# A change to a kernel

A Trainium2 kernel in raw Bass. Each change is traced through the code before it is run; then its result is given, and at the end why.

## The inputs

From the reference program:

~~~python
kernel_name = 'mk_adj_resnorm_d4_adj_r2_e2d566'
~~~

The reference program's inputs, by name, type and shape:

~~~text
x: float32 [4096, 128]
adj: float32 [4096, 4096]
L0_gnn_W_in: float32 [128, 128]
L0_gnn_W_out: float32 [128, 128]
L1_gnn_t: float32 [1]
L1_gnn_alpha: float32 [1]
L1_gnn_W: float32 [128, 128]
L1_gnn_b: float32 [128]
L2_gnn_W0: float32 [3, 128, 128]
L2_gnn_b0: float32 [128]
L2_gnn_W1: float32 [3, 128, 128]
L2_gnn_b1: float32 [128]
L3_gnn_beta1: float32 [1]
L3_gnn_beta2: float32 [1]
~~~

## The kernel

This version passes the check below. Parts that the changes do not touch are left out, as marked.

~~~python
import concourse.bass as bass
from concourse import mybir
from contextlib import ExitStack
def build_gnn_stack(nc, x, adj, w_in, w_out, alpha, w1t, b1, w2a, b2a, w2b, b2b, beta1, beta2, out):
    fp32 = mybir.dt.float32
    fp32r = mybir.dt.float32r
    ALU = mybir.AluOpType
    ACT = mybir.ActivationFunctionType
    AX = mybir.AxisListType
    P = 128
    N, D = x.shape
    NT = N // P
    Q = 32
    NA = P // Q
    RANGE = N // NA
    CH = 512
# ... lines 17 to 28 stand in the diff
    EPS = 1e-5
    NEG = -1e9
# ... lines 31 to 36 stand in the diff
    ELU_PASSES = [3, 5]
    FOLD_PASSES = [0, 1, 2, 3, 4]
    def nth(passes, p, k):
        return NCH * passes.index(p) + k
    ctx = ExitStack()
    with ctx:
        def sb(name, shape, dt=fp32):
            return ctx.enter_context(nc.sbuf_tensor(name, shape, dt))
        def sem(name):
            return ctx.enter_context(nc.semaphore(name))
        sc = sb("sc", [P, 3])
        ident = sb("ident", [P, P])
        mhalf = sb("mhalf", [P, TPC])
        stats = sb("stats", [P, TPC, 6])
        mv = sb("mv", [P, TPC, 2])
        var_s = sb("var_s", [P, TPC])
# ... lines 53 to 72 stand in the diff
            w1_s = sb_a("w1_s", [P, D])
            w2_s = sb_a("w2_s", [P, 2, 3, D])
            b1_s = sb_a("b1_s", [P, D])
# ... lines 76 to 83 left out
            inv_c = sb_a("inv_c", [P, NT // 2])
# ... lines 85 to 98 left out
        q_h = sb("q_h", [P, 2, P], fp32r)
        q_l = sb("q_l", [P, 2, P], fp32r)
        mx = sb("mx", [P, 2, 4])
# ... lines 102 to 107 stand in the diff
        psum = ctx.enter_context(nc.psum_tensor("psum", [P, 8, CH], fp32))
        tflat = tring[:, :, :, :].rearrange("p a b c -> p (a b c)")
        out_s = tflat[:, 0:OC]
# ... lines 111 to 116 stand in the diff
        x_in = sem("x_in")
        ident_ready = sem("ident_ready")
# ... lines 119 to 122 left out
        o_mm = sem("o_mm")
        o_res = sem("o_res")
# ... lines 125 to 131 stand in the diff
        y_used = sem("y_used")
        post = sem("post")
        elu_in = sem("elu_in")
        elu_out = sem("elu_out")
        var_ready = sem("var_ready")
        rstd_ready = sem("rstd_ready")
        ss_ready = sem("ss_ready")
        rn_ready = sem("rn_ready")
        ys_ready = sem("ys_ready")
        ns_ready = sem("ns_ready")
        xn_copied = sem("xn_copied")
        folded = sem("folded")
# ... lines 144 to 147 left out
        a_loaded = [[sem(f"a_loaded{i}_{q}") for q in range(4)] for i in range(FR)]
# ... lines 149 to 172 left out
        hns_ready = sem("hns_ready")
        hx_ready = sem("hx_ready")
# ... lines 175 to 181 stand in the diff
        out_done = sem("out_done")
        out_free = sem("out_free")
        def pairs(eng, body):
            body(0, 0)
            body(1, 1)
            with eng.Fori(1, NCH // 2) as m:
                body(m * 2, 0)
                body(m * 2 + 1, 1)
        def before(passes, p, k):
            whole = NCH * len([q for q in passes if q < p])
            return whole + k if p in passes else whole
        def wait_apart(eng, semaphore, value):
            eng.wait_ge(semaphore, value)
            eng.sem_inc(carried, 1)
        def wait_some(eng, semaphore, value):
            if not (isinstance(value, int) and value <= 0):
                eng.wait_ge(semaphore, value)
# ... lines 199 to 212 left out
        def row(ap):
            return ap.rearrange("p a d -> p (a d)")
        class Steps:
            def __init__(self, eng, semaphore, base):
                self.eng, self.semaphore, self.base, self.n = eng, semaphore, base, 0
            def inc(self, instruction):
                instruction.then_inc(self.semaphore, 1)
                self.n += 1
# ... lines 221 to 224 left out
        def _(sp):
            for sweep in range(2):
                for n in range(NO):
                    sp.wait_ge(o_pe, sweep * NO + n + 1)
                    sp.wait_ge(o_act, sweep * (OT * NO) + OT * (n + 1))
                    sp.wait_ge(o_dve, sweep * NO + n + 1)
                    src = adj[n * OT * P:(n + 1) * OT * P, sweep * OC:(sweep + 1) * OC]
                    sp.dma_start(ring[:, n % FR, :].rearrange("p (t c) -> p t c", t=OT),
                                 src.rearrange("(t p) c -> p t c", p=P)).then_inc(loaded[n % FR], 16)
            sp.wait_ge(o_pe, 2 * NO + FR)
# ... lines 235 to 249 stand in the diff
                    sp.wait_ge(hk_stored, 16 * (NT // 2))
                    sp.dma_start(xt[:, :], hk_d).then_inc(h_loaded[0], 16)
                    sp.wait_ge(h_stored, 16 * (NT // 2))
                    sp.dma_start(xn[:, :, :], h_d.rearrange("(t p) d -> p t d", p=P)).then_inc(h_loaded[1], 16)
                with sp.Fori(0, NT // 4) as g:
                    for tt in range(4):
                        for q in range(4):
                            wait_apart(sp, tp_done, g * 32 + (8 * NT * layer + 8 * tt + 2 * q + 2))
# ... lines 258 to 260 left out
        N_CONSTS = 11
        LOADS_O = 2 * NO // FR * 16
# ... lines 263 to 269 stand in the diff
            pe.sem_inc(tp_done, 8 * FR)
            pe.wait_ge(consts, 16 * N_CONSTS)
            pe.wait_ge(x_in, 16 * (1 + NA))
            pe.wait_ge(ident_ready, 4)
            with pe.Fori(0, 2) as sweep:
                pe.wait_ge(o_res, sweep + 1)
                for n in range(NO):
                    pe.wait_ge(loaded[n % FR], sweep * (LOADS_O // 2) + 16 * (n // FR + 1))
# ... lines 278 to 284 stand in the diff
                pe.wait_ge(o_copied, sweep * 2 + 2)
                for t in range(NT // 2):
                    nc.tensor.matmul(psum[:, t // TPC, t % TPC * D:(t % TPC + 1) * D],
                                     out_s[:, t * P:(t + 1) * P], w_out_s[:, :], start=True, stop=True)
                for t in range(NT // 2):
                    last = nc.tensor.matmul(psum[:, 4, t:t + 1], col_s[:, t * P:(t + 1) * P], ones[:, :],
# ... lines 291 to 306 stand in the diff
                    if p in AGG_DVE:
                        pe.wait_ge(agg_dve, nth(AGG_DVE, p, 0) + k + 1)
                    pe.wait_ge(y_used, NCH * p + k + 1)
# ... lines 310 to 322 left out
                            last = nc.tensor.matmul(o, agg_s[:, cut], w[:, 2, :], start=False, stop=True)
                    last.then_inc(y_ready, 1)
# ... lines 325 to 339 stand in the diff
                    for u in range(NU):
                        multiply(k, parity, u)
                        if u == 1 and not first:
                            rows(k - 1)
                    if not first:
                        columns(k - 1)
# ... lines 346 to 413 left out
        POST_STEPS = {"in": 2, "l1": 3, "cheb1": 0, "cheb2": 1, "cheb2f": 6}
        H_STEPS = (3, 6)
        @block.vector
# ... lines 417 to 423 stand in the diff
            ve.wait_ge(x_in, 16 * (1 + NA))
            ve.wait_ge(consts, 16 * N_CONSTS)
            deg_c = psum[:, 4, 0:NT // 2]
            with ve.Fori(0, 2) as sweep:
                steps = Steps(ve, dve_step, sweep * SWEEP_STEPS)
                acc = psum[:, 4:8, :].rearrange("p b c -> p (b c)")
                for n in range(NO):
                    ve.wait_ge(loaded[n % FR], sweep * (LOADS_O // 2) + 16 * (n // FR + 1))
# ... lines 432 to 440 left out
                    ve.sem_inc(o_dve, 1)
# ... lines 442 to 450 left out
                steps.inc(nc.vector.reciprocal(inv_c[:, :], tmp_b[:, half]))
                steps.wait()
                for t in range(NT // 2):
# ... lines 454 to 460 stand in the diff
            ve.wait_ge(o_res, 3)
            deg = rowp[:, 0, :]
            steps.inc(nc.vector.tensor_tensor(deg, rowp[:, 0, :], rowp[:, 1, :], ALU.add))
# ... lines 464 to 485 left out
            def moments(steps, src, tiles):
# ... lines 487 to 490 left out
                for t in range(tiles):
                    last = nc.vector.bn_aggr(mv[:, t, :], stats[:, t, :])
# ... lines 493 to 509 stand in the diff
                    ve.wait_ge(xt_done, before(X_PASSES, p, 0) + 1)
                    cut = bass.ds(k * CH, CH)
                    if kind == "l1":
                        ve.wait_ge(agg_act, k + (NCH * p + 1))
# ... lines 514 to 541 stand in the diff
                        if kind == "in":
                            for t in range(TPC):
                                tile = bass.ds(k * TPC + t, 1)
# ... lines 545 to 550 left out
                        elif kind == "l1":
                            for t in range(TPC):
                                tile = bass.ds(k * TPC + t, 1)
                                last = nc.vector.scalar_tensor_tensor(
                                    rs[:, t, :], psum[:, 2, t * D:(t + 1) * D], inv_1[:, tile], b1_s[:, :],
# ... lines 556 to 570 stand in the diff
                                last = nc.vector.tensor_tensor(rs[:, t, :], psum[:, 2, t * D:(t + 1) * D],
                                                               b2_s[:, (p - 3) // 2, :], ALU.add)
                            last.then_inc(y_used, 1)
                            ve.wait_ge(y_used, seen)
                            if p == 5:
                                wait_some(ve, x_ready, before(X_PASSES, p, k))
                            nc.vector.tensor_scalar(ns[:, :, :], rs[:, :, :], 0.0, None, ALU.min).then_inc(elu_in, 1)
                            ve.wait_ge(elu_in, k + (before(ELU_PASSES, p, 0) + 1))
                            steps.inc(nc.vector.tensor_scalar(rs[:, :, :], rs[:, :, :], 0.0, None, ALU.max))
                    elif stage == 1:
                        if kind in ("in", "l1"):
                            ys_free(k)
                            layernorm(k, before(LN_PASSES, p, 0), rs)
                        elif kind == "cheb2":
# ... lines 585 to 607 stand in the diff
                        steps.wait()
                        nc.vector.tensor_scalar(ss[:, :], ss[:, :], NORM_MIN2, None, ALU.max).then_inc(ss_ready, 1)
                    elif stage == 3:
# ... lines 611 to 634 stand in the diff
            for layer in range(2):
                R0 = NT * layer
                G0 = NT // 2 * layer
                def mask(g, tt, q):
                    ve.wait_ge(a_loaded[tt][q], g * 16 + 16 * (NT // 4 * layer + 1))
                    part = ring[:, tt, q * 2 * CH:(q + 1) * 2 * CH]
                    nc.vector.tensor_scalar(part, part, 0.0, NEG, ALU.is_le, ALU.mult).then_inc(masked, 1)
                def query_low(g, tt):
                    ve.wait_ge(qh_ready, g * 4 + (R0 + tt + 1))
                    nc.vector.tensor_tensor(q_l[:, tt % 2, :], q_f[:, 1, :], q_h[:, tt % 2, :].bitcast(fp32),
                                            ALU.subtract).then_inc(ql_ready, 1)
                def values_low(part):
                    ve.wait_ge(v_high, 2 * layer + part + 1)
                    half = slice(part * (NT // 2), (part + 1) * (NT // 2))
                    nc.vector.tensor_tensor(v_l[:, half, :], xn[:, half, :], v_h[:, half, :].bitcast(fp32),
                                            ALU.subtract).then_inc(v_split, 1)
# ... lines 651 to 700 left out
                def step(g, tt, scores, back, ends):
# ... lines 702 to 704 left out
                    for q in range(4):
                        if scores:
                            wait_apart(ve, s_ready, g * 16 + (4 * (R0 + tt) + q + 1))
                            b = 2 * (q % 2)
                            part = ring[:, tt, q * 2 * CH:(q + 1) * 2 * CH]
# ... lines 710 to 734 left out
                for part in range(4):
                    cut = slice(part * (N // 4), (part + 1) * (N // 4))
                    ve.wait_ge(k_high, 4 * layer + part + 1)
# ... lines 738 to 744 left out
        @block.scalar
        def _(act):
# ... lines 747 to 755 stand in the diff
            act.dma_start(w1_s[:, :], w1t).then_inc(consts, 16)
            act.dma_start(w2_s[:, 0], w2a.rearrange("j d e -> d j e")).then_inc(consts, 16)
            act.dma_start(w2_s[:, 1], w2b.rearrange("j d e -> d j e")).then_inc(consts, 16)
            act.dma_start(b1_s[:, :], b1.partition_broadcast(P)).then_inc(consts, 16)
            act.dma_start(b2_s[:, 0], b2a.partition_broadcast(P)).then_inc(consts, 16)
            act.dma_start(b2_s[:, 1], b2b.partition_broadcast(P)).then_inc(consts, 16)
# ... lines 762 to 767 stand in the diff
                    tile = ring[:, n % FR, :].rearrange("p (t c) -> p t c", t=OT)
                    for t in range(OT):
                        act.wait_ge(o_act, sweep * (OT * NO) + (OT * (FR + n) + t))
# ... lines 771 to 774 left out
                act.wait_ge(o_pe, sweep * NO + (NO + FR))
                nc.scalar.activation(out_s, psum[:, 0:4, :].rearrange("p b c -> p (b c)"), ACT.Copy)\
                  .then_inc(o_copied, 1)
                act.wait_ge(o_dve, sweep * NO + (NO + FR))
# ... lines 779 to 785 stand in the diff
                    act.wait_ge(y_ready, k + (NCH * p + 1))
                    if kind in ("cheb2", "cheb2f"):
                        act.wait_ge(xt_done, before(X_PASSES, p, 0) + 1)
                        nc.scalar.activation(st0[:, :], xt[:, cut], ACT.Copy)
# ... lines 790 to 796 stand in the diff
                    elif kind == "in":
                        nc.scalar.activation(agg_s[:, :], psum[:, parity, :], ACT.Copy).then_inc(agg_act, 1)
                    else:
                        wait_some(act, agg_act, NCH * p)
                        nc.scalar.activation(t1t[:, cut], psum[:, parity, :], ACT.Copy)
                        nc.scalar.activation(agg_s[:, :], psum[:, parity, :], ACT.Copy).then_inc(agg_act, 1)
                def elu(k):
                    if p in ELU_PASSES:
                        act.wait_ge(elu_in, k + (before(ELU_PASSES, p, 0) + 1))
                        nc.scalar.activation(ns[:, :, :], ns[:, :, :], ACT.Exp).then_inc(elu_out, 1)
                def columns(k):
# ... lines 808 to 822 stand in the diff
                if layer == 1:
                    act.wait_ge(h_loaded[0], 16)
                for part in range(4):
                    cut = slice(part * (N // 4), (part + 1) * (N // 4))
                    nc.scalar.activation(k_h[:, cut], xt[:, cut], ACT.Copy).then_inc(k_high, 1)
                def query_high(g, tt):
                    act.wait_ge(q_made, g * 4 + (R0 + tt + 1))
                    nc.scalar.activation(q_h[:, tt % 2, :], q_f[:, 1, :], ACT.Copy).then_inc(qh_ready, 1)
                def step(g, tt, scores, back, ends):
# ... lines 832 to 834 left out
                    for w in range(8):
                        if exp and w % 2 == 0:
# ... lines 837 to 840 left out
                            part = ring[:, slot, q * 2 * CH:(q + 1) * 2 * CH]
# ... lines 842 to 853 left out
                    if ends and tt % 2 == 0:
                        act.wait_ge(pv_done, G + (G0 + 1))
                        act.wait_ge(ot_ready, G + (G0 + 1))
                        nc.scalar.activation(o_s[:, :], psum[:, 6, 0:PT2], ACT.Copy).then_inc(o_staged, 1)
                    if ends and tt % 2 and layer == 0:
                        act.wait_ge(hk_free, G + 1)
                        act.wait_ge(hx_ready, G + 1)
                        nc.scalar.activation(hk[:, :], psum[:, 7, PT2:2 * PT2], ACT.Copy).then_inc(hk_ready, 1)
# ... lines 862 to 864 left out
                for part in range(2):
                    half = slice(part * (NT // 2), (part + 1) * (NT // 2))
                    nc.scalar.activation(v_h[:, half, :], xn[:, half, :], ACT.Copy).then_inc(v_high, 1)
                attention(act, step)
        @block.gpsimd
        def _(pool):
            nc.gpsimd.memset(ones[:, :], 1.0).then_inc(ident_ready, 1)
            nc.gpsimd.memset(mhalf[:, :], -0.5).then_inc(ident_ready, 1)
            nc.gpsimd.memset(ident[:, :], 0.0).then_inc(ident_ready, 1)
            pool.wait_ge(ident_ready, 3)
            nc.gpsimd.affine_select(out=ident[:, :], in_=ident[:, :], compare_op=ALU.not_equal, fill=1.0,
# ... lines 876 to 905 stand in the diff
                    if not (layer == 0 and isinstance(g, int) and g * 4 + tt == 0):
                        pool.wait_ge(ql_ready, g * 4 + (R0 + tt))
                    cut = bass.ds(g * (4 * P) + tt * P, P)
                    nc.gpsimd.tensor_tensor(q_f[:, 0, :], k_h[:, cut].bitcast(fp32), k_l[:, cut].bitcast(fp32),
                                            ALU.add).then_inc(q_raw, 1)
# ... lines 911 to 915 left out
                def step(g, tt, scores, back, ends):
# ... lines 917 to 919 left out
                    if ends and tt % 2 and layer == 0:
# ... lines 921 to 924 left out
                        nc.gpsimd.tensor_tensor(rn[:, 0:2], ss[:, 0:2], mhalf[:, 0:2], ALU.pow).then_inc(hrn_ready, 1)
# ... lines 926 to 954 left out
def kernel(**inputs):
# ... lines 956 to 961 left out
    for name in _INS:
# ... lines 963 to 967 left out
        args.append(nc.dram_tensor(f"in_{name}_dram", a.shape, mybir.dt.from_np(a.dtype),
                                   kind="ExternalInput").ap())
# ... lines 970 to 973 left out
~~~

## The check

Each version is built for the chip and then run in the instruction-level simulator with its race detector on. The run must end, and the outputs must be finite and agree with the reference within bounds. A version can fail by a data race, a semaphore race, a deadlock, NaN or inf, wrong values, a read of memory that it has not written, or a refusal by the build. The simulator fills memory that was never written with NaN and refuses most reads of bytes that still belong to an earlier tile. The race detector takes semaphore waits and drains, with what follows from them, as order. Queue order serves between TensorE's matmuls and transposes, except in the row-tile case below; on another engine it does not order a compute instruction's write after an earlier compute instruction's read, whatever the distance. It also counts as data races, when nothing orders them, two engines on one PSUM bank and 32-partition quadrant, reads included; two matmuls from different row tiles of one tiling mode into one bank and quadrant; and two Pool instructions in which different Q7 cores both read or both write the same 16 partitions, the cores being counted from each operand's start partition. A wait on an engine's compute instruction covers its earlier compute instructions. Most reads of SBUF or PSUM bytes last written under another tensor's name are refused, padding included.

## Change 1, to the kernel above

~~~diff
--- before.py
+++ after.py
@@ -17,12 +17,16 @@
     NCH = N // CH
     TPC = CH // P
     GR = CH // Q
-    NQ = 4
-    QC = RANGE // NQ
-    NU = 2 * NQ
-    SETS = QC // Q // 2
+    NU = 8
+    QC = RANGE // NU
+    SETS = QC // Q
+    TILE = SETS * CH
+    ORDER = (0, 2, 1, 4, 3, 6, 5, 7)
+    LR = 4
+    SR = 4
+    HR = 2
+    WR = 2
     FR = 4
-    TR = 4
     OC = N // 2
     OT = 2
     NO = NT // OT
@@ -31,6 +35,7 @@
     LEAK = 0.3
     NORM_MIN2 = 1e-24
     KINDS = ["in", "l1", "cheb1", "cheb2", "cheb1", "cheb2f"]
+    RES_PASSES = [1, 5]
     AGG_DVE = [1, 3, 5]
     X_PASSES = [0, 1, 3, 5]
     LN_PASSES = [0, 1, 5]
@@ -53,20 +58,28 @@
         rstd = sb("rstd", [P, TPC])
         ss = sb("ss", [P, TPC])
         rn = sb("rn", [P, TPC])
-        ring = sb("ring", [P, FR, GR * QC])
+        with nc.sbuf_tensor("ring", [P, FR, N], fp32) as ring:
+            pass
+        load_ring = sb("load_ring", [P, LR, TILE])
+        high_ring = sb("high_ring", [P, HR, SETS, CH], fp32r)
+        whole_ring = sb("whole_ring", [P, WR, SETS, CH])
         with ExitStack() as passes_ctx:
             def sb_a(name, shape, dt=fp32):
                 return passes_ctx.enter_context(nc.sbuf_tensor(name, shape, dt))
-            xn = sb_a("xn", [P, NT, D])
             xt = sb_a("xt", [P, N])
-            tring = sb_a("tring", [P, TR, SETS, CH])
-            xf = sb_a("xf", [P, 2, NT, D])
             t1t = sb_a("t1t", [P, N])
+            with nc.sbuf_tensor("tring", [P, SR, SETS, CH], fp32) as tring:
+                pass
+            low_ring = sb_a("low_ring", [P, SR, SETS, CH], fp32r)
+            with nc.sbuf_tensor("xf32", [P, 2, 2, NA, 6, D], fp32) as xf32:
+                pass
+            xf = sb_a("xf", [P, 2, 2, NA, 6, D], fp32r)
             agg_s = sb_a("agg_s", [P, CH])
             st0 = sb_a("st0", [P, CH])
             st1 = sb_a("st1", [P, CH])
             rs = sb_a("rs", [P, TPC, D])
-            ys = sb_a("ys", [P, TPC, D])
+            ys = sb_a("ys", [P, 8, D], fp32r)
+            xr = sb_a("xr", [P, 2, TPC, D])
             ns = sb_a("ns", [P, TPC, D])
             w_in_s = sb_a("w_in_s", [P, D])
             w_out_s = sb_a("w_out_s", [P, D])
@@ -102,6 +115,8 @@
         nmx = sb("nmx", [P, 4])
         esum = sb("esum", [P, NT, 4])
         rsum = sb("rsum", [P, 2])
+        x1_d = nc.dram_tensor("x1_d", [N, D], fp32, kind="Internal").ap()
+        x2_d = nc.dram_tensor("x2_d", [N, D], fp32, kind="Internal").ap()
         x3_d = nc.dram_tensor("x3_d", [N, D], fp32, kind="Internal").ap()
         h_d = nc.dram_tensor("h_d", [N, D], fp32, kind="Internal").ap()
         hk_d = nc.dram_tensor("hk_d", [P, N], fp32, kind="Internal").ap()
@@ -111,6 +126,24 @@
         col_s = tflat[:, OC:2 * OC]
         junk = tflat[:, 2 * OC:3 * OC]
         res = t1t[:, :].rearrange("p (t d) -> p t d", d=D)
+        x0 = xt[:, :].rearrange("p (t d) -> p t d", d=D)
+        xn = res
+        x_folded = xf32[:, 1].rearrange("p k s j d -> p (k s j) d")[:, 0:NT, :]
+        def split_tile(u):
+            return tring[:, u // 2 % SR]
+        def low_tile(u):
+            return low_ring[:, u // 2 % SR]
+        def high_tile(u):
+            return high_ring[:, u // 2 % HR]
+        def whole_tile(u):
+            return whole_ring[:, u // 2 % WR]
+        ROW_SLOT = (6, 2, 7, 5)
+        PART_SLOT = (0, 2, 3, 5)
+        ys32 = ys[:, :, :].bitcast(fp32)
+        ys_even = ys32[:, 6:8, :]
+        ys_odd = ys32[:, 2:6:3, :]
+        ys_high_part = ys[:, 0:4:3, :]
+        ys_low_part = ys[:, 1:5:3, :]
         loaded = [sem(f"loaded{i}") for i in range(FR)]
         consts = sem("consts")
         carried = sem("carried")
@@ -125,7 +158,16 @@
         dve_step = sem("dve_step")
         pool_step = sem("pool_step")
         transposed = sem("transposed")
+        high_made = sem("high_made")
+        low_made = sem("low_made")
         mm_done = sem("mm_done")
+        x_high = sem("x_high")
+        x_split = sem("x_split")
+        xr_in = [sem("xr_in0"), sem("xr_in1")]
+        xr_used = sem("xr_used")
+        ys_high = sem("ys_high")
+        ys_low = sem("ys_low")
+        x_stored = sem("x_stored")
         agg_act = sem("agg_act")
         agg_dve = sem("agg_dve")
         y_ready = sem("y_ready")
@@ -175,7 +217,6 @@
         hk_ready = sem("hk_ready")
         hk_stored = sem("hk_stored")
         hk_free = sem("hk_free")
-        x3_stored = sem("x3_stored")
         x3_loaded = sem("x3_loaded")
         h_loaded = [sem("hk_loaded"), sem("hv_loaded")]
         out_ready = sem("out_ready")
@@ -235,15 +276,23 @@
             sp.wait_ge(o_act, OT * (2 * NO + FR))
             sp.wait_ge(o_dve, 2 * NO + FR)
             for p in range(6):
-                with sp.Fori(0, NCH) as k:
-                    for h in range(NQ):
-                        wait_apart(sp, transposed, k * (2 * NQ) + (2 * NQ * NCH * p + 2 * h + 2))
-                        for a in range(NA):
-                            c0 = RANGE * a + QC * h
-                            src = adj[bass.ds(k * CH, CH), c0:c0 + QC]
-                            dst = ring[Q * a:Q * (a + 1), h, :].rearrange("p (g c) -> p g c", c=QC)
-                            sp.dma_start(dst, src.rearrange("(g q) c -> q g c", q=Q)).then_inc(loaded[h], 16)
-            sp.wait_ge(transposed, 2 * NQ * NCH * 6 + 2 * FR)
+                with sp.Fori(0, NCH // 2) as m:
+                    for kk in range(2):
+                        for i in range(NU):
+                            wait_apart(sp, transposed, m * (2 * NU) + (NU * (NCH * p + kk) + i + 1))
+                            for a in range(NA):
+                                c0 = RANGE * a + QC * ORDER[i]
+                                src = adj[bass.ds(m * (2 * CH) + kk * CH, CH), c0:c0 + QC]
+                                dst = load_ring[Q * a:Q * (a + 1), i % LR, :].rearrange("p (g c) -> p g c", c=QC)
+                                sp.dma_start(dst, src.rearrange("(g q) c -> q g c", q=Q))\
+                                  .then_inc(loaded[i % LR], 16)
+                        if p in RES_PASSES:
+                            sp.wait_ge(x_stored, 32 * NCH * (RES_PASSES.index(p) + 1))
+                            wait_apart(sp, xr_used, m * 2 + (nth(RES_PASSES, p, kk) + 1))
+                            x_d = x1_d if p == 1 else x2_d
+                            sp.dma_start(xr[:, kk], x_d[bass.ds(m * (2 * CH) + kk * CH, CH), :]
+                                         .rearrange("(t p) d -> p t d", p=P)).then_inc(xr_in[kk], 16)
+            sp.wait_ge(mm_done, NU * NCH * 6 + NU)
             for layer in range(2):
                 if layer == 1:
                     sp.wait_ge(pv_done, NT // 2)
@@ -263,7 +312,7 @@
         @block.tensor
         def _(pe):
             pe.sem_inc(o_pe, FR)
-            pe.sem_inc(mm_done, TR)
+            pe.sem_inc(mm_done, NU)
             pe.sem_inc(y_ready, 1)
             pe.sem_inc(o_mm, 1)
             pe.sem_inc(ot_ready, 1)
@@ -278,7 +327,7 @@
                     tile = ring[:, n % FR, :].rearrange("p (t c) -> p t c", t=OT)
                     for t in range(OT):
                         for c in range(OC // CH):
-                            last = nc.tensor.matmul(psum[:, c, :], xn[:, n * OT + t, :],
+                            last = nc.tensor.matmul(psum[:, c, :], x0[:, n * OT + t, :],
                                                     tile[:, t, c * CH:(c + 1) * CH],
                                                     start=(n + t == 0), stop=(n == NO - 1 and t == OT - 1))
                     last.then_inc(o_pe, 1)
@@ -291,16 +340,31 @@
                                             start=True, stop=True)
                 last.then_inc(o_mm, 1)
             pe.wait_ge(o_res, 3)
+            pe.wait_ge(x_split, 4)
             for p in range(6):
                 kind = KINDS[p]
                 if p > 0:
                     pe.wait_ge(folded, 16 * NA * NCH * p)
                 def multiply(k, parity, u):
-                    pe.wait_ge(transposed, NU * NCH * p + k * NU + u + 1 + 2 * FR)
+                    kk, t = divmod(u, TPC)
+                    if u % 2 == 0:
+                        pe.wait_ge(low_made, k * (NU // 2) + (NU // 2 * NCH * p + u // 2 + 1))
+                        high, low = high_tile(u), low_tile(u)
+                    else:
+                        pe.wait_ge(transposed, k * NU + (NU * NCH * p + ORDER.index(u) + 1 + LR))
+                        whole = whole_tile(u)
                     for s in range(SETS):
-                        b = u * SETS + s
-                        last = nc.tensor.matmul(psum[:, parity, :], xf[:, p % 2, b, :], tring[:, u % TR, s, :],
-                                                start=(b == 0), stop=(b == NT - 1))
+                        part = PART_SLOT[t]
+                        x_part = xf[:, p % 2, kk, s, part, :]
+                        start, stop = u + s == 0, (u == NU - 1 and s == SETS - 1)
+                        if u % 2 == 0:
+                            nc.tensor.matmul(psum[:, parity, :], x_part, high[:, s, :], start=start, stop=stop)
+                            nc.tensor.matmul(psum[:, parity, :], x_part, low[:, s, :], start=False, stop=stop)
+                            last = nc.tensor.matmul(psum[:, parity, :], xf[:, p % 2, kk, s, part + 1, :],
+                                                    high[:, s, :], start=False, stop=stop)
+                        else:
+                            last = nc.tensor.matmul(psum[:, parity, :], xf32[:, p % 2, kk, s, part, :], whole[:, s, :],
+                                                    start=start, stop=stop)
                     last.then_inc(mm_done, 1)
                 def rows(k):
                     pe.wait_ge(agg_act, NCH * p + k + 1)
@@ -325,15 +389,14 @@
                 def columns(k):
                     if p not in X_PASSES:
                         return
-                    src = ys
                     if p == 5:
-                        src = ns
                         pe.wait_ge(ns_ready, k + 1)
                     else:
                         pe.wait_ge(ys_ready, NCH * p + k + 1)
                     pe.wait_ge(xt_done, before(X_PASSES, p, k) + 1)
                     for t in range(TPC):
-                        last = nc.tensor.transpose(psum[:, 3, t * P:(t + 1) * P], src[:, t, :], ident[:, :])
+                        src = ns[:, t, :] if p == 5 else ys32[:, ROW_SLOT[t], :]
+                        last = nc.tensor.transpose(psum[:, 3, t * P:(t + 1) * P], src, ident[:, :])
                     last.then_inc(x_ready, 1)
                 def chunk(k, parity):
                     first = isinstance(k, int) and k == 0
@@ -417,7 +480,8 @@
         def _(ve):
             ve.sem_inc(o_dve, FR)
             ve.sem_inc(o_res, 1)
-            ve.sem_inc(transposed, 2 * FR)
+            ve.sem_inc(transposed, LR)
+            ve.sem_inc(xr_used, 2)
             ve.sem_inc(y_used, 1)
             ve.sem_inc(s_masked, 2)
             ve.sem_inc(ev_low, 2)
@@ -454,7 +518,7 @@
                     node_tile = bass.ds(sweep * (NT // 2) + t, 1)
                     last = nc.vector.scalar_tensor_tensor(
                         row(res[:, node_tile, :]), psum[:, t // TPC, t % TPC * D:(t % TPC + 1) * D],
-                        inv_c[:, t:t + 1], row(xn[:, node_tile, :]), ALU.mult, ALU.add)
+                        inv_c[:, t:t + 1], row(x0[:, node_tile, :]), ALU.mult, ALU.add)
                 last.then_inc(o_res, 1)
             steps = Steps(ve, dve_step, 2 * SWEEP_STEPS)
             ve.wait_ge(o_act, OT * (2 * NO + FR))
@@ -493,17 +557,16 @@
                 steps.inc(last)
                 steps.wait()
                 nc.vector.tensor_scalar(var_s[:, 0:tiles], mv[:, 0:tiles, 1], EPS, None, ALU.add).then_inc(var_ready, 1)
-            post_base = 0
-            for p in range(6):
+            def transpose(p, k, i):
+                u = ORDER[i]
+                ve.wait_ge(loaded[i % LR], k * (32 * NA) + (LOADS_O + 16 * NA * (2 * NCH * p + i // LR + 1)))
+                back = NU if u % 2 == 0 else 2 * WR
+                ve.wait_ge(mm_done, k * NU + (NU * NCH * p + u + 1 - back + NU))
+                dst = split_tile(u) if u % 2 == 0 else whole_tile(u)
+                src = load_ring[:, i % LR, :].rearrange("p (g b q) -> p g b q", g=GR, q=Q)
+                nc.vector.transpose(dst.rearrange("p b (g q) -> p g b q", q=Q), src).then_inc(transposed, 1)
+            def pass_steps(p, post_base):
                 kind = KINDS[p]
-                def transpose(k, u):
-                    if u % 2 == 0:
-                        ve.wait_ge(loaded[u // 2], LOADS_O + 16 * NA * (NCH * p + 1) + k * (16 * NA))
-                    ve.wait_ge(mm_done, NU * NCH * p + k * NU + u + 1)
-                    src = ring[:, u // 2, :].rearrange("p (g b q) -> p g b q", g=GR, q=Q)
-                    src = src[:, :, u % 2 * SETS:(u % 2 + 1) * SETS, :]
-                    dst = tring[:, u % TR].rearrange("p b (g q) -> p g b q", q=Q)
-                    nc.vector.transpose(dst, src).then_inc(transposed, 1)
                 def aggregate(k, parity):
                     if p not in AGG_DVE:
                         return
@@ -514,28 +577,34 @@
                         ins = nc.vector.scalar_tensor_tensor(agg_s[:, :], xt[:, cut], om_a[:, :], agg_s[:, :],
                                                              ALU.mult, ALU.add)
                     else:
-                        ve.wait_ge(mm_done, k * NU + (NU * (NCH * p + 1) + TR))
+                        ve.wait_ge(mm_done, k * NU + (NU * (NCH * p + 2)))
                         ve.wait_ge(y_ready, k + (NCH * p + 1))
                         ins = nc.vector.scalar_tensor_tensor(agg_s[:, :], psum[:, parity, :], 2.0, xt[:, cut],
                                                              ALU.mult, ALU.subtract)
                     ins.then_inc(agg_dve, 1)
                 def ys_free(k):
-                    wait_some(ve, xn_copied, before(LN_PASSES, p, k))
+                    wait_some(ve, x_stored, before(LN_PASSES, p, k) * 32)
+                    if p == 5:
+                        wait_some(ve, xn_copied, k)
                     wait_some(ve, folded, before(FOLD_PASSES, p, k) * (16 * NA))
                     wait_some(ve, x_ready, before(X_PASSES, p, k))
-                    if p == 5:
-                        wait_some(ve, x3_stored, k * 16)
                 def layernorm(k, p_index, src):
                     ve.wait_ge(rstd_ready, k + (p_index + 1))
                     for t in range(TPC):
-                        last = nc.vector.tensor_scalar(ys[:, t, :], src[:, t, :], mv[:, t, 0:1], rstd[:, t:t + 1],
-                                                       ALU.subtract, ALU.mult)
+                        last = nc.vector.tensor_scalar(ys32[:, ROW_SLOT[t], :], src[:, t, :], mv[:, t, 0:1],
+                                                       rstd[:, t:t + 1], ALU.subtract, ALU.mult)
                     last.then_inc(ys_ready, 1)
-                def epilogue(k, stage):
+                    high_part(k)
+                def high_part(k):
+                    if p in FOLD_PASSES:
+                        ve.wait_ge(ys_ready, k + (NCH * p + 1))
+                        nc.vector.tensor_copy(ys_high_part, ys_even).then_inc(ys_high, 1)
+                def residual(k, parity):
+                    ve.wait_ge(xr_in[parity], k * 8 + (16 - 8 * parity + 8 * NCH * RES_PASSES.index(p)))
+                def epilogue(k, parity, stage):
                     if stage == 0:
                         state[0] = Steps(ve, post, k * POST_STEPS[kind] + post_base)
                     steps = state[0]
-                    chunk = bass.ds(k * TPC, TPC)
                     seen = k + (NCH * p + 2)
                     if stage == 0:
                         ve.wait_ge(y_ready, seen)
@@ -556,15 +625,18 @@
                                     ALU.mult, ALU.add)
                             last.then_inc(y_used, 1)
                             ve.wait_ge(y_used, seen)
+                            residual(k, parity)
                             steps.inc(nc.vector.scalar_tensor_tensor(rs[:, :, :], rs[:, :, :], 0.0,
-                                                                     xn[:, chunk, :], ALU.max, ALU.add))
+                                                                     xr[:, parity], ALU.max, ALU.add))
                             steps.wait()
+                            ve.sem_inc(xr_used, 1)
                             moments(steps, rs, TPC)
                         elif kind == "cheb1":
                             ys_free(k)
-                            nc.vector.tensor_copy(ys[:, :, :].rearrange("p t d -> p (t d)"), psum[:, 2, :])\
-                              .then_inc(ys_ready, 1)
-                            ve.wait_ge(ys_ready, k + (NCH * p + 1))
+                            y = psum[:, 2, :].rearrange("p (t d) -> p t d", d=D)
+                            nc.vector.tensor_copy(ys_even, y[:, 0:4:2, :])
+                            nc.vector.tensor_copy(ys_odd, y[:, 1:4:2, :]).then_inc(ys_ready, 1)
+                            high_part(k)
                             ve.sem_inc(y_used, 1)
                         else:
                             for t in range(TPC):
@@ -585,23 +657,29 @@
                             ys_free(k)
                             steps.wait()
                             ve.wait_ge(elu_out, k + (before(ELU_PASSES, p, 0) + 1))
-                            nc.vector.scalar_tensor_tensor(ys[:, :, :], ns[:, :, :], -1.0, rs[:, :, :],
+                            nc.vector.scalar_tensor_tensor(ys_even, ns[:, 0:4:2, :], -1.0, rs[:, 0:4:2, :],
+                                                           ALU.add, ALU.add)
+                            nc.vector.scalar_tensor_tensor(ys_odd, ns[:, 1:4:2, :], -1.0, rs[:, 1:4:2, :],
                                                            ALU.add, ALU.add).then_inc(ys_ready, 1)
+                            high_part(k)
                         elif kind == "cheb2f":
                             steps.wait()
                             ve.wait_ge(elu_out, k + (before(ELU_PASSES, p, 0) + 1))
                             steps.inc(nc.vector.scalar_tensor_tensor(rs[:, :, :], ns[:, :, :], -1.0, rs[:, :, :],
                                                                      ALU.add, ALU.add))
                             steps.wait()
-                            steps.inc(nc.vector.tensor_tensor(rs[:, :, :], rs[:, :, :], xn[:, chunk, :], ALU.add))
+                            residual(k, parity)
+                            steps.inc(nc.vector.tensor_tensor(rs[:, :, :], rs[:, :, :], xr[:, parity], ALU.add))
                             steps.wait()
+                            ve.sem_inc(xr_used, 1)
                             moments(steps, rs, TPC)
                     elif stage == 2 and kind == "cheb2f":
                         ys_free(k)
                         layernorm(k, before(LN_PASSES, p, 0), rs)
                         ve.wait_ge(ys_ready, k + (NCH * p + 1))
                         for t in range(TPC):
-                            last = nc.vector.tensor_tensor_reduce(out=rs[:, t, :], in0=ys[:, t, :], in1=ys[:, t, :],
+                            last = nc.vector.tensor_tensor_reduce(out=rs[:, t, :], in0=ys32[:, ROW_SLOT[t], :],
+                                                                  in1=ys32[:, ROW_SLOT[t], :],
                                                                   scale=1.0, scalar=0.0, op0=ALU.mult, op1=ALU.add,
                                                                   accum_out=ss[:, t:t + 1])
                         steps.inc(last)
@@ -611,24 +689,42 @@
                         if kind == "cheb2f":
                             ve.wait_ge(rn_ready, k + 1)
                             for t in range(TPC):
-                                last = nc.vector.tensor_scalar(ns[:, t, :], ys[:, t, :], rn[:, t:t + 1], None, ALU.mult)
+                                last = nc.vector.tensor_scalar(ns[:, t, :], ys32[:, ROW_SLOT[t], :], rn[:, t:t + 1], None,
+                                                               ALU.mult)
                             last.then_inc(ns_ready, 1)
                         assert steps.n == POST_STEPS[kind], (kind, steps.n)
                 state = [None]
+                return aggregate, epilogue
+            post_base = 0
+            aggregate, epilogue = None, None
+            for p in range(6):
+                last_aggregate, last_epilogue = aggregate, epilogue
+                aggregate, epilogue = pass_steps(p, post_base)
                 def chunk(k, parity):
-                    first = isinstance(k, int) and k == 0
-                    for u in range(NU):
-                        transpose(k, u)
-                        if u == 1 and not first:
-                            aggregate(k - 1, 1 - parity)
-                        if 3 <= u <= 6 and not first:
-                            epilogue(k - 1, u - 3)
+                    for i in range(4):
+                        transpose(p, k, i)
+                    if isinstance(k, int) and k == 0:
+                        if p > 0:
+                            last_aggregate(NCH - 1, 1)
+                            for stage in range(4):
+                                last_epilogue(NCH - 1, 1, stage)
+                        for i in range(4, NU):
+                            transpose(p, k, i)
+                        return
+                    aggregate(k - 1, 1 - parity)
+                    for i in range(4, NU - 1):
+                        transpose(p, k, i)
+                    epilogue(k - 1, 1 - parity, 0)
+                    epilogue(k - 1, 1 - parity, 1)
+                    transpose(p, k, NU - 1)
+                    epilogue(k - 1, 1 - parity, 2)
+                    epilogue(k - 1, 1 - parity, 3)
                 pairs(ve, chunk)
-                aggregate(NCH - 1, 1)
-                for stage in range(4):
-                    epilogue(NCH - 1, stage)
-                post_base += NCH * POST_STEPS[kind]
-            ve.wait_ge(xn_copied, 3 * NCH)
+                post_base += NCH * POST_STEPS[KINDS[p]]
+            aggregate(NCH - 1, 1)
+            for stage in range(4):
+                epilogue(NCH - 1, 1, stage)
+            ve.wait_ge(xn_copied, NCH)
             ve.wait_ge(x_ready, 4 * NCH)
             ve.wait_ge(xt_done, 4 * NCH + 1)
             h_base = 0
@@ -747,9 +843,9 @@
             act.sem_inc(o_act, OT * FR)
             act.sem_inc(xt_done, 1)
             act.sem_inc(hk_ready, 1)
-            act.dma_start(xn[:, :, :], x.rearrange("(t p) d -> p t d", p=P)).then_inc(x_in, 16)
+            act.dma_start(x0, x.rearrange("(t p) d -> p t d", p=P)).then_inc(x_in, 16)
             for a in range(NA):
-                act.dma_start(xf[Q * a:Q * (a + 1), 0], x[RANGE * a:RANGE * (a + 1), :]
+                act.dma_start(x_folded[Q * a:Q * (a + 1)], x[RANGE * a:RANGE * (a + 1), :]
                               .rearrange("(b q) d -> q b d", q=Q)).then_inc(x_in, 16)
             act.dma_start(w_out_s[:, :], w_out).then_inc(consts, 16)
             act.dma_start(w_in_s[:, :], w_in).then_inc(consts, 16)
@@ -762,6 +858,12 @@
             act.dma_start(sc[:, 0:1], alpha.partition_broadcast(P)).then_inc(consts, 16)
             act.dma_start(sc[:, 1:2], beta1.partition_broadcast(P)).then_inc(consts, 16)
             act.dma_start(sc[:, 2:3], beta2.partition_broadcast(P)).then_inc(consts, 16)
+            act.wait_ge(x_in, 16 * (1 + NA))
+            for kk in range(2):
+                for t in (0, 2):
+                    b0 = (kk * TPC + t) * NA
+                    nc.scalar.activation(xf[:, 0, kk, :, PART_SLOT[t], :], x_folded[:, b0:b0 + NA, :], ACT.Copy)\
+                      .then_inc(x_high, 1)
             with act.Fori(0, 2) as sweep:
                 for n in range(NO):
                     act.wait_ge(loaded[n % FR], sweep * (LOADS_O // 2) + 16 * (n // FR + 1))
@@ -779,7 +881,11 @@
                 nc.scalar.activation(col_s, psum[:, 4:8, :].rearrange("p b c -> p (b c)"), ACT.Copy)\
                   .then_inc(o_copied, 1)
             act.wait_ge(consts, 16 * N_CONSTS)
-            for p in range(6):
+            def high_part(p, k, u):
+                act.wait_ge(transposed, k * NU + (NU * NCH * p + ORDER.index(u) + 1 + LR))
+                act.wait_ge(mm_done, k * NU + (NU * NCH * p + u + 1 - 2 * HR + NU))
+                nc.scalar.activation(high_tile(u), split_tile(u), ACT.Copy).then_inc(high_made, 1)
+            def pass_steps(p):
                 kind = KINDS[p]
                 def stage(k, parity):
                     cut = bass.ds(k * CH, CH)
@@ -790,7 +896,7 @@
                         act.wait_ge(agg_act, NCH * p)
                         nc.scalar.activation(st1[:, :], t1t[:, cut], ACT.Copy).then_inc(agg_act, 1)
                         return
-                    act.wait_ge(mm_done, k * NU + (NU * (NCH * p + 1) + TR))
+                    act.wait_ge(mm_done, k * NU + (NU * (NCH * p + 2)))
                     if kind == "l1":
                         nc.scalar.activation(agg_s[:, :], psum[:, parity, :], ACT.Identity, scale=sc[:, 0:1])\
                           .then_inc(agg_act, 1)
@@ -808,15 +914,48 @@
                     if p in X_PASSES:
                         wait_apart(act, x_ready, k + (before(X_PASSES, p, 0) + 1))
                         nc.scalar.activation(xt[:, bass.ds(k * CH, CH)], psum[:, 3, :], ACT.Copy).then_inc(xt_done, 1)
+                def store(k):
+                    if p in LN_PASSES:
+                        x_d = (x1_d, x2_d, x3_d)[LN_PASSES.index(p)]
+                        wait_apart(act, ys_ready, k + (NCH * p + 1))
+                        rows = x_d[bass.ds(k * CH, CH), :].rearrange("(t p) d -> p t d", p=P)
+                        act.dma_start(rows[:, 0:4:2, :], ys_even).then_inc(x_stored, 16)
+                        act.dma_start(rows[:, 1:4:2, :], ys_odd).then_inc(x_stored, 16)
+                return stage, elu, columns, store
+            stage, elu, columns, store = None, None, None, None
+            def last_chunk():
+                columns(NCH - 2)
+                stage(NCH - 1, 1)
+                elu(NCH - 1)
+                store(NCH - 1)
+                columns(NCH - 1)
+            for p in range(6):
                 def chunk(k, parity):
-                    stage(k, parity)
-                    if not (isinstance(k, int) and k == 0):
-                        columns(k - 1)
-                    elu(k)
-                pairs(act, chunk)
-                columns(NCH - 1)
+                    first = isinstance(k, int) and k == 0
+                    high_part(p, k, 0)
+                    high_part(p, k, 2)
+                    if first:
+                        if p > 0:
+                            last_chunk()
+                    else:
+                        if not (isinstance(k, int) and k == 1):
+                            columns(k - 2)
+                        stage(k - 1, 1 - parity)
+                    high_part(p, k, 4)
+                    if not first:
+                        elu(k - 1)
+                    high_part(p, k, 6)
+                    if not first:
+                        store(k - 1)
+                chunk(0, 0)
+                stage, elu, columns, store = pass_steps(p)
+                chunk(1, 1)
+                with act.Fori(1, NCH // 2) as m:
+                    chunk(m * 2, 0)
+                    chunk(m * 2 + 1, 1)
+            last_chunk()
             act.wait_ge(xt_done, 4 * NCH + 1)
-            act.wait_ge(xn_copied, 3 * NCH)
+            act.wait_ge(xn_copied, NCH)
             for layer in range(2):
                 R0 = NT * layer
                 G0 = NT // 2 * layer
@@ -876,30 +1015,60 @@
                                     base=0, pattern=[[-1, P]], channel_multiplier=1).then_inc(ident_ready, 1)
             pool.sem_inc(hy_free, 1)
             pool.sem_inc(hk_free, 1)
+            pool.wait_ge(x_in, 16 * (1 + NA))
+            for kk in range(2):
+                for t in range(TPC):
+                    b0 = (kk * TPC + t) * NA
+                    x_sets = x_folded[:, b0:b0 + NA, :]
+                    if t % 2 == 0:
+                        pool.wait_ge(x_high, 2 * kk + t // 2 + 1)
+                        nc.gpsimd.tensor_tensor(xf[:, 0, kk, :, PART_SLOT[t] + 1, :], x_sets,
+                                                xf[:, 0, kk, :, PART_SLOT[t], :].bitcast(fp32), ALU.subtract)
+                    else:
+                        nc.gpsimd.tensor_copy(xf32[:, 0, kk, :, PART_SLOT[t], :], x_sets)\
+                          .then_inc(x_split, 1)
+            def low_part(p, k, u):
+                pool.wait_ge(high_made, NU // 2 * (NCH * p + k) + u // 2 + 1)
+                nc.gpsimd.tensor_tensor(low_tile(u), split_tile(u), high_tile(u).bitcast(fp32), ALU.subtract)\
+                  .then_inc(low_made, 1)
+            def variance(p, k):
+                if p in LN_PASSES:
+                    pool.wait_ge(var_ready, nth(LN_PASSES, p, k) + 1)
+                    nc.gpsimd.tensor_tensor(rstd[:, :], var_s[:, :], mhalf[:, :], ALU.pow).then_inc(rstd_ready, 1)
+            def fold(p, k):
+                m, kk = divmod(k, 2)
+                if p in FOLD_PASSES:
+                    pool.wait_ge(ys_high, nth(FOLD_PASSES, p, k) + 1)
+                    nc.gpsimd.tensor_tensor(ys_low_part, ys_even, ys_high_part.bitcast(fp32), ALU.subtract)\
+                      .then_inc(ys_low, 1)
+                    pool.wait_ge(ys_low, nth(FOLD_PASSES, p, k) + 1)
+                    for s in range(NA):
+                        pool.dma_start(xf[Q * m:Q * (m + 1), (p + 1) % 2, kk, s], ys[Q * s:Q * (s + 1), 0:6, :])\
+                          .then_inc(folded, 16)
+                if p == 5:
+                    pool.wait_ge(ys_ready, NCH * p + k + 1)
+                    nc.gpsimd.tensor_copy(xn[:, k * TPC:(k + 1) * TPC:2, :], ys_even)
+                    nc.gpsimd.tensor_copy(xn[:, k * TPC + 1:(k + 1) * TPC:2, :], ys_odd).then_inc(xn_copied, 1)
+                    pool.wait_ge(ss_ready, k + 1)
+                    nc.gpsimd.tensor_tensor(rn[:, :], ss[:, :], mhalf[:, :], ALU.pow).then_inc(rn_ready, 1)
             for p in range(6):
-                for m in range(NCH // 2):
-                    for kk in range(2):
-                        if p in LN_PASSES:
-                            pool.wait_ge(var_ready, m * 2 + (before(LN_PASSES, p, 0) + kk + 1))
-                            nc.gpsimd.tensor_tensor(rstd[:, :], var_s[:, :], mhalf[:, :], ALU.pow)\
-                              .then_inc(rstd_ready, 1)
-                        pool.wait_ge(ys_ready, m * 2 + (NCH * p + kk + 1))
-                        if p in FOLD_PASSES:
-                            for s in range(NA):
-                                b0 = NT // 2 * kk + s
-                                dst = xf[Q * m:Q * (m + 1), (p + 1) % 2, b0:NT // 2 * kk + NT // 2:NA, :]
-                                pool.dma_start(dst, ys[Q * s:Q * (s + 1), :, :]).then_inc(folded, 16)
-                        if p == 5:
-                            rows = (2 * m + kk) * CH
-                            pool.dma_start(x3_d[rows:rows + CH, :].rearrange("(t p) d -> p t d", p=P), ys[:, :, :])\
-                              .then_inc(x3_stored, 16)
-                        if p in LN_PASSES:
-                            nc.gpsimd.tensor_copy(xn[:, bass.ds(m * (2 * TPC) + kk * TPC, TPC), :], ys[:, :, :])\
-                              .then_inc(xn_copied, 1)
-                        if p == 5:
-                            pool.wait_ge(ss_ready, m * 2 + (kk + 1))
-                            nc.gpsimd.tensor_tensor(rn[:, :], ss[:, :], mhalf[:, :], ALU.pow).then_inc(rn_ready, 1)
-            pool.wait_ge(x3_stored, 16 * NCH)
+                for k in range(NCH):
+                    low_part(p, k, 0)
+                    low_part(p, k, 2)
+                    if k > 0:
+                        low_part(p, k, 4)
+                        variance(p, k - 1)
+                        low_part(p, k, 6)
+                        fold(p, k - 1)
+                    else:
+                        if p > 0:
+                            variance(p - 1, NCH - 1)
+                            fold(p - 1, NCH - 1)
+                        low_part(p, k, 4)
+                        low_part(p, k, 6)
+            variance(5, NCH - 1)
+            fold(5, NCH - 1)
+            pool.wait_ge(x_stored, 32 * 3 * NCH)
             for layer in range(2):
                 R0 = NT * layer
                 def query(g, tt):
~~~

### Trace

1. Hunks in order.
 - Constants: NU=8, QC=RANGE/8, SETS=QC/32, the ORDER table, and ring depths LR=4, SR=4, HR=2, WR=2.
 - Buffers: `ring` is allocated and released at once. `load_ring`, `high_ring` and `whole_ring` follow. `tring` is released under `low_ring`, and `xf32` is released under `xf`. `ys` grows to 8 slots, `xr` is new, and `xn` moves onto `t1t`.
 - DRAM `x1_d` and `x2_d`, the views, and semaphores `high_made`, `low_made`, `x_high`, `x_split`, `xr_in`, `xr_used`, `ys_high`, `ys_low`, `x_stored`.
 - SP: loads per tile, plus residual loads.
 - PE: three fp32r matmuls on even tiles, one fp32 matmul on odd tiles.
 - DVE: new transpose order, split of ys, residual from `xr`, last epilogue moved into the next pass.
 - ACT: high parts and stores. Pool: low parts, variance, fold.

2. Sizes. `xf[Q * m:Q * (m + 1)...]` with m up to NCH/2-1 and four 32-partition groups fits NCH=8, so N=4096, NT=32, RANGE=1024, QC=128, SETS=4, TILE=2048. `ring` is 64 KiB; `load_ring` 32 + `high_ring` 16 + `whole_ring` 16 = 64 KiB, the same bytes. In the pass region xn leaves (-16), xf grows 32 to 48 (+16), ys +2, xr +4: about 6 KiB more. The total cannot be formed because lines 76 to 98 are left out.

3. Loads. Tile g waits `transposed` for g+1 with 4 added at the start, so tile g-4 has been transposed. `loaded[i % LR]` gains 64 per tile; chunk 0 of pass 0 at i=4 waits LOADS_O+128, the second tile of slot 0. A middle chunk k=3 at i=0 waits 3*128+64 more than LOADS_O, its seventh tile. The two counts agree.

4. Transpose reuse. `mm_done` starts at 8. For even u, `back`=8 gives 8K+u+1, which is tile (K-1,u) finished; split slot u//2 is unique in a chunk. For odd u, `back`=4 waits for tile u-4, and whole slots 0,1,0,1 for u=1,3,5,7 agree. ACT's `high_tile` also waits for u-4, with slots 0,1,0,1 for u=0,2,4,6. No overwrite is left open.

5. Does the low part overwrite `split_tile` before ACT reads it? Pool waits `high_made`, which follows ACT's read; its own read and write use the same addresses. PE waits `low_made`. The bytes are read as `tring` when last written as `tring`, and as `low_ring` once Pool has written them under that name. The pair is sound.

6. Could chunk k lock up? DVE does u=0,2,1,4, aggregate(k-1), u=3,6,5, epilogue stages 0 and 1, u=7, stages 2 and 3. u=5 needs (K,1) and u=7 needs (K,3). PE does u=0,1, rows(k-1), then 2 onward. ACT does high 0, high 2, columns(k-2), stage(k-1), high 4 after (K,0), elu(k-1), high 6 after (K,2), store(k-1). rows(k-1) needs stage(k-1) and aggregate(k-1); both precede what depends on rows. Pool does low 4 before variance(k-1), low 6 before fold(k-1), and neither needs a later DVE stage than those already issued. No cycle shows.

7. Pass boundary. DVE transposes u=0,2,1,4 of pass p, then runs last_epilogue. ACT makes high 0 and 2, then last_chunk. Pool does low 0, low 2, then variance and fold of p-1. PE's `folded` wait for 512*p is met by that fold. `last_chunk` runs with the old `stage`, because names are rebound after `chunk(0, 0)`. This terminates.

8. Residual. `xr_in[parity]`: k=0 waits 16, k=1 waits 8+8=16, k=6 waits 64, k=7 waits 56+8=64; pass 5 adds 64. `xr_used` starts at 2 and SP waits k+1, so chunk k-2 has been consumed. At pass 1 SP waits `x_stored` 256 only after the first eight tile loads; DVE reaches the last pass-0 epilogue after four transposes, so store(7) can occur. Closed.

9. Indices. Transposed tile u, set s, partition 32a+q is node 1024a+32(4u+s)+q. The initial `b0=(kk*TPC+t)*NA` gives 4u+s. Fold sends chunk 2m+kk, tile t, partition 32s+q to range m, set s, slot of t. `ROW_SLOT` and `PART_SLOT` agree: 2 and 5 hold odd tiles, 0/1 and 3/4 the split even ones. Values land in the right place.

10. `xn` on `t1t`: Pool writes chunk k in pass 5 after `ys_ready`, which follows ACT's read of `t1t[:, cut]` into st1 by way of agg_act, PE rows and y_ready. `x0` on `xt` is read only in the sweeps. Closed.

11. Now the aliased pair `xf32` and `xf`: under which name are the odd-slot bytes written before each read? In pass 0 Pool runs `nc.gpsimd.tensor_copy(xf32[:, 0, kk, :, PART_SLOT[t], :], x_sets)`, and PE reads `xf32[:, p % 2, kk, s, part, :]` after `x_split` 4. Names agree. The even high and low slots are written and read as `xf`; names agree too.

12. Pass 1, chunk 0, u=1: t=1, part=2. PE again reads `xf32[:, 1, 0, s, 2, :]`. The last writer of that range is the fold, `pool.dma_start(xf[Q * m:Q * (m + 1), (p + 1) % 2, kk, s], ys[Q * s:Q * (s + 1), 0:6, :])`, slots 0 to 5 under the name `xf`. Earlier `x_folded` had written part of it as `xf32`, but the fold covers every byte of these slots, and PE waits `folded` for all of them. No line writes half 1 as `xf32` after that.

13. Could these count as one tensor? `xf32` comes from its own `nc.sbuf_tensor("xf32", ...)`, whose context ends before `sb_a("xf", ...)` takes the address. It is not a bitcast of `xf`, unlike `ys32`, which is `ys[:, :, :].bitcast(fp32)`. The check refuses this read of bytes last written under another tensor's name, so the first odd tile of pass 1 meets it on every schedule.

14. The same DMA ends in an fp32r tensor. The Trainium skill's DMA page says a float32r destination always casts, permitted from GpSimd, so slots 2 and 5 may also lose low bits before the fp32 matmul. The size against the bounds is unknown, and this is met no earlier than step 12.

15. Weighing. Semaphore counts, slot reuse and indices hold; the space total stays open. The certain fault by the stated rule is PE's read of `xf32` in pass 1 over bytes written as `xf`. The forecast is a refused read, with the remaining doubt in how strictly two names at one address are told apart.

Verdict before the run: it reads memory that it has not written, or goes out of bounds (chance of passing: 27 in 100).

### Result

The version read memory that it had not written, or went out of bounds.

~~~text
RuntimeError: Attempt to read data for sbuf tensor xf32 (id: 23) accessed memory that's potentially conflicting with
  - xf (line 68, 
~~~

## Trying a fix

Step 12 found this: the message's `xf32` (id: 23) is the name that odd tiles are read by, and `xf` (line 68, where the message is cut) is the fold's name. A repair must fold slots 2 and 5 as fp32 under `xf32`, which also settles step 14.

~~~diff
--- before.py
+++ after.py
@@ -345,5 +345,5 @@
                 kind = KINDS[p]
                 if p > 0:
-                    pe.wait_ge(folded, 16 * NA * NCH * p)
+                    pe.wait_ge(folded, 32 * NA * NCH * p)
                 def multiply(k, parity, u):
                     kk, t = divmod(u, TPC)
@@ -587,5 +587,5 @@
                     if p == 5:
                         wait_some(ve, xn_copied, k)
-                    wait_some(ve, folded, before(FOLD_PASSES, p, k) * (16 * NA))
+                    wait_some(ve, folded, before(FOLD_PASSES, p, k) * (32 * NA))
                     wait_some(ve, x_ready, before(X_PASSES, p, k))
                 def layernorm(k, p_index, src):
@@ -1044,6 +1044,9 @@
                     pool.wait_ge(ys_low, nth(FOLD_PASSES, p, k) + 1)
                     for s in range(NA):
-                        pool.dma_start(xf[Q * m:Q * (m + 1), (p + 1) % 2, kk, s], ys[Q * s:Q * (s + 1), 0:6, :])\
-                          .then_inc(folded, 16)
+                        split_dst = xf[Q * m:Q * (m + 1), (p + 1) % 2, kk, s].rearrange("q (g j) d -> q g (j d)", j=3)
+                        split_src = ys[Q * s:Q * (s + 1), 0:6, :].rearrange("q (g j) d -> q g (j d)", j=3)
+                        pool.dma_start(split_dst[:, :, 0:2 * D], split_src[:, :, 0:2 * D]).then_inc(folded, 16)
+                        pool.dma_start(xf32[Q * m:Q * (m + 1), (p + 1) % 2, kk, s, 2:6:3, :],
+                                       ys32[Q * s:Q * (s + 1), 2:6:3, :]).then_inc(folded, 16)
                 if p == 5:
                     pool.wait_ge(ys_ready, NCH * p + k + 1)
~~~

Odd slots are now written and read only as `xf32`, split slots of each folded half only as `xf`, and the fp32 copy does not round. Each fold issues eight DMAs instead of four, so both printed `folded` waits double to 32 * NA per chunk; no buffer grows. A wait in a left-out line, a refusal of the strided access, or a second fault hidden by the first remains possible, but passing is more likely than not. Chance of passing: 70 in 100.

The patched version passed the check.

The run confirms that writing the odd slots of the fold under `xf32` removes the refusal and that the doubled `folded` waits fit; it was not run on a chip. The word "must" before the patch was too strong: PE could also read the odd slots through a `bitcast` of `xf`, if pass 0's odd slots too are written through `xf` itself. The patch cures the fault for the check and keeps the change's design, but gives up the one-DMA copy of slots 0 to 5: each fold issues eight DMAs. Whether the fp32r copy would have lost bits, step 14's doubt, the two runs printed here do not show.

## Why change 1 failed

The rule comes from the check: most reads of bytes last written under another tensor's name are refused. Before the change one fp32 tensor `xf` held both halves; the first load, the fold and PE's matmul all used that name, so no read could meet a foreign one.

In the failing version the `folded` wait orders PE's read after the DMA, but order does not change the name.

On a chip. Only the checker objects to this; by the code and the pages no harm to the result on a chip follows (not run).

The trace in hindsight. The cause forecast was reached. Steps 11 to 13 decided it, and they hold: pass 0 agrees in names, pass 1 does not, and `xf32` is a separate allocation, no bitcast. Recounted: 512 per pass for `folded` in the failing version and 1024 in the patched version, 448 above `LOADS_O` for the first tile of chunk 3 in pass 0, 256 for `x_stored`, residual waits of 16 and 64.

The result settles step 13's question, that two names at one address are told apart. Step 14's doubt, a casting DMA into float32r, does not arise for slots 2 and 5 in the patched version, which copies them from fp32 to fp32. Step 2's space total rested on left-out lines; the error came from a read, so the build had accepted the space.

To carry over. When a change places two tensor names at one address, whatever their dtypes, list for each range of bytes and each pass which name wrote the bytes last and which name reads them. A `bitcast` of the one tensor keeps the name, a second allocation does not.
